# A change to a kernel

A Trainium2 kernel in raw Bass. Each change is traced through the code before it is run; then its result is given, and at the end why.

## The inputs

From the reference program:

~~~python
kernel_name = 'mk_gnn_preln_d1_gnn_r8_7be8d4'
_drawn_inputs = setup_inputs
def setup_inputs(seed: int=0):
    np.random.seed(seed)
    _w = jnp.asarray
    def _rec_inputs():
        import jax
        import jax.numpy as jnp
        _gk = jax.random.key(seed)
        x = -0.0006008 + 1.001 * jax.random.normal(jax.random.fold_in(_gk, 1), (6250, 256), jnp.float32)
        _s = jax.random.randint(jax.random.fold_in(_gk, 2), (100000,), 0, 6250, jnp.int32)
        _d = jax.random.randint(jax.random.fold_in(_gk, 3), (100000,), 0, 6250, jnp.int32)
        _loop = jnp.arange(6250, dtype=jnp.int32)
        src = jnp.concatenate([_s, _d, _loop])
        dst = jnp.concatenate([_d, _s, _loop])
        _o = jnp.argsort(dst, stable=True)
        src = src[_o]
        dst = dst[_o]
        edge_attr_64 = 0.000151818 + 1.00006 * jax.random.normal(jax.random.fold_in(_gk, 12), (206250, 64), jnp.float32)
        return (x, src, dst, edge_attr_64)
    x, src, dst, edge_attr_64 = _rec_inputs()
    def _L0_gnn_setup():
        import jax, jax.numpy as jnp
        import numpy as np
        N_NODES = 1250
        N_EDGES = 40000
        HIDDEN = 256
        N_RBF = 64
        key = jax.random.key(seed)
        k = jax.random.split(key, 8)
        h = jax.random.normal(k[0], (N_NODES, HIDDEN), dtype=jnp.float32)
        i = jax.random.randint(k[1], (N_EDGES,), 0, N_NODES)
        j = jax.random.randint(k[2], (N_EDGES,), 0, N_NODES)
        rbf = jax.random.normal(k[3], (N_EDGES, N_RBF), dtype=jnp.float32)
        s1 = 1.0 / np.sqrt(HIDDEN + N_RBF)
        s2 = 1.0 / np.sqrt(HIDDEN)
        W1 = jax.random.uniform(k[4], (HIDDEN + N_RBF, HIDDEN), minval=-s1, maxval=s1, dtype=jnp.float32)
        b1 = jax.random.uniform(k[5], (HIDDEN,), minval=-s1, maxval=s1, dtype=jnp.float32)
        W2 = jax.random.uniform(k[6], (HIDDEN, HIDDEN), minval=-s2, maxval=s2, dtype=jnp.float32)
        b2 = jax.random.uniform(k[7], (HIDDEN,), minval=-s2, maxval=s2, dtype=jnp.float32)
        return {'h': h, 'i': i, 'j': j, 'rbf': rbf, 'W1': W1, 'b1': b1, 'W2': W2, 'b2': b2}
    _L0_gnn_all = _L0_gnn_setup()
    _L0_gnn_in = {k: v for k, v in _L0_gnn_all.items() if k in ('W1', 'b1', 'W2', 'b2')}
    del _L0_gnn_all
    return {'x': x, 'src': src, 'dst': dst, 'edge_attr_64': edge_attr_64, 'L0_gnn_W1': _L0_gnn_in['W1'], 'L0_gnn_b1': _L0_gnn_in['b1'], 'L0_gnn_W2': _L0_gnn_in['W2'], 'L0_gnn_b2': _L0_gnn_in['b2']}
def setup_inputs(seed=0):
    import zlib
    import numpy as np
    out = dict(_drawn_inputs(seed))
    spreads = {}
    factors = {}
    for name, (base, spread) in spreads.items():
        noise = np.random.default_rng([zlib.crc32(name.encode()), seed]).standard_normal(out[name].shape)
        drawn = base * np.exp(spread * noise) if base else spread * noise
        out[name] = jnp.asarray(drawn.astype(out[name].dtype))
    for name, factor in factors.items():
        out[name] = (out[name] * factor).astype(out[name].dtype)
    return out
~~~

## The kernel

This version passes the check below. Parts that the changes do not touch are left out, as marked.

~~~python
import concourse.bass as bass
from concourse import mybir
from contextlib import ExitStack
P = 128
def gnn_layer_kernel(nc, x, src, dst, rbf, w1, b1, w2, b2, out):
    F32, I32, BF16 = mybir.dt.float32, mybir.dt.int32, mybir.dt.bfloat16
    ALU, ACT, AX = mybir.AluOpType, mybir.ActivationFunctionType, mybir.AxisListType
    ds = bass.ds
    N, C = x.shape
    E, R = rbf.shape
    KC = C // P
    NB = -(-N // P)
    NF = N // P
    NR = N - NF * P
    CB = 7
    EPS = 1e-5
    G = 4
    GE = G * P
    GROUPS = -(-E // GE)
    LAST = GROUPS - 1
    OLD = GROUPS * GE - E
    GT = -(-GROUPS // P)
    GL = GROUPS - (GT - 1) * P
    WN = P - R
    assert NR > 0 and NB % CB == 0 and NB % 2 == 1 and GROUPS % 2 == 1 and 0 < OLD < GE
    K = 4
    assert K == G
    W = C + 4
    Q = 8
    QB = P // Q
    V = W + Q
    NT = (NB + 1) * P
    ZR = NT // P // 2
    FAR = 2 * P
    p_dram = nc.dram_tensor("p_rows", (NB * P, C), F32).ap()
    tables = [nc.dram_tensor(f"table{k}", (NT, W), F32).ap() for k in range(K)]
    ends_dram = nc.dram_tensor("ends", (GT * P, 2), F32).ap()
    halves_dram = nc.dram_tensor("src_halves", (GT * P, 2, GE), BF16).ap()
# ... lines 39 to 41 left out
    with ctx:
        def sb(name, shape, dt=F32):
            return ctx.enter_context(nc.sbuf_tensor(name, shape, dt))
        def ps(name, shape, dt=F32):
            return ctx.enter_context(nc.psum_tensor(name, shape, dt))
        def sem(name):
            return ctx.enter_context(nc.semaphore(name))
        def sems(name, n):
            return [sem(f"{name}{i}") for i in range(n)]
        ident = sb("ident", [P, P])
        ones2 = sb("ones2", [2, P], BF16)
        w1a = sb("w1a", [P, KC, C])
        w2s = sb("w2s", [P, KC, C])
        b1b = sb("b1b", [P, C])
        b2b = sb("b2b", [P, C])
        zero = sb("zero", [P, ZR * W])
        bits = sb("bits", [P, Q])
        belowf = sb("belowf", [P, Q])
        below = sb("below", [P, Q], I32)
# ... lines 61 to 67 left out
        mom = sb("mom", [P, 4, NB])
        rstd = sb("rstd", [P, NB])
        nmr = sb("nmr", [P, NB])
        hs = sb("hs", [P, 2, C])
        hT = sb("hT", [P, 2, KC, P])
        prow = sb("prow", [P, 2, C])
        src_rows = sb("src_rows", [P, GT, GE], I32)
        dst_rows = sb("dst_rows", [P, GT, GE], I32)
        src_f = sb("src_f", [P, GT, GE])
# ... lines 77 to 101 left out
        shifted = sb("shifted", [P, G])
        rows = sb("rows", [P, 2, G], I32)
        dst_index = sb("dst_index", [P, 2, G], I32)
        slots = 2 * G * C
        assert 2 * slots + 2 * K * W <= ZR * W
        gathered_rows = zero[:, 0:slots].rearrange("p (s j c) -> p s j c", s=2, j=G)
        pre = zero[:, slots:2 * slots].rearrange("p (s j c) -> p s j c", s=2, j=G)
        tabs = zero[:, 2 * slots:2 * slots + 2 * K * W].rearrange("p (s k w) -> p s k w", s=2, k=K)
        pair = sb("pair", [P, 2, K // 2, W])
        cnt = sb("cnt", [P, 2, 1])
        sT, base, outs = hT, hs, prow
        ps_t = ps("ps_t", [P, G, P])
        ps_b = ps("ps_b", [P, G, P])
        ps_z = ps("ps_z", [P, G, C])
        ps_s = ps("ps_s", [P, G, 512])
        consts_in, consts_done, pool_step = sem("consts_in"), sem("consts_done"), sem("pool_step")
        pool_turn, sp_turn, dve_step, dve_misc = sem("pool_turn"), sem("sp_turn"), sem("dve_step"), sem("dve_misc")
        zero_ready, tables_zero, pad_ready = sem("zero_ready"), sem("tables_zero"), sem("pad_ready")
        rows_clear, ends_in, ends_ready, ends_out = sem("rows_clear"), sem("ends_in"), sem("ends_ready"), sem("ends_out")
        spans_in, general_ready, halves_ready, halves_out = (
            sem("spans_in"), sem("general_ready"), sem("halves_ready"), sem("halves_out"))
        line_ready, cols_ps, cols_sb = sem("line_ready"), sem("cols_ps"), sem("cols_sb")
        x_in, stats_ready = sem("x_in"), sem("stats_ready")
        var_ready, std_ready, norm_ready = sem("var_ready"), sem("std_ready"), sem("norm_ready")
        h_ready, h_added, hT_ps, hT_sb = sem("h_ready"), sem("h_added"), sem("hT_ps"), sem("hT_sb")
        p_ps, p_sb, p_out = sem("p_ps"), sem("p_sb"), sems("p_out", 2)
        rbf_in, window_in, line_in = sems("rbf_in", 2), sems("window_in", 2), sems("line_in", 2)
        onehot_ready, lhs_ps, lhs_sb = sem("onehot_ready"), sem("lhs_ps"), sem("lhs_sb")
        z_ps, silu_ready, bcast_ps, same_ready = sem("z_ps"), sem("silu_ready"), sem("bcast_ps"), sem("same_ready")
        sums_ps, sums_sb, lead_step, rows_ready = sem("sums_ps"), sem("sums_sb"), sem("lead_step"), sem("rows_ready")
        scattered = sems("scattered", K)
        index_ready, gathered, pre_ready = sem("index_ready"), sems("gathered", 2), sem("pre_ready")
        tabs_in, out_done = sems("tabs_in", 2), sems("out_done", 2)
        pair_ready, sT_ps, sT_sb, agg_ps = sem("pair_ready"), sem("sT_ps"), sem("sT_sb"), sem("agg_ps")
        cnt_ready, base_ready, out_ready = sem("cnt_ready"), sem("base_ready"), sem("out_ready")
        block = ctx.enter_context(nc.Block())
        def over_blocks(eng, step):
            step(0, 0, 0, P, True)
            step(1, 0, 1, P, True)
            with eng.Fori(1, NF // 2) as q:
                step(q * 2, q, 0, P, False)
                step(q * 2 + 1, q, 1, P, False)
            step(NB - 1, NF // 2, 0, NR, False)
        def over_turns(eng, turn):
            turn(0, 0, 0)
            turn(1, 0, 1)
            with eng.Fori(1, LAST // 2 - 1) as q:
                turn(q * 2, q, 0)
                turn(q * 2 + 1, q, 1)
            for t in range(LAST - 2, LAST + 2):
                turn(t, t // 2, t % 2)
        def known(t):
            return isinstance(t, int)
        def exists(g):
            return not known(g) or 0 <= g <= LAST
        def before(g):
            return not known(g) or g >= 2
        @block.sync
        def _(sp):
            sp.wait_ge(rows_clear, 2)
            full = (GT - 1) * P
# ... lines 163 to 178 left out
            sp.dma_start(all_ends[:, :, :].rearrange("p g k -> p (g k)"),
                         ends_dram.rearrange("g k -> (g k)").partition_broadcast(P)).then_inc(spans_in, 16)
            sp.wait_ge(halves_ready, 2)
            sp.dma_start(halves_dram.rearrange("(t r) h c -> r t h c", r=P), halves[:, :, :, :]).then_inc(halves_out, 16)
            def store_p(b, q, s, n, first):
                sp.wait_ge(p_sb, b + 1)
                sp.sem_inc(sp_turn)
                sp.dma_start(p_dram[ds(b * P, P), :], prow[:, s, :]).then_inc(p_out[s], 16)
            over_blocks(sp, store_p)
            sp.wait_ge(halves_out, 16)
            sp.wait_ge(p_out[0], 16 * (NB // 2 + 1))
            sp.wait_ge(p_out[1], 16 * (NB // 2))
            sp.wait_ge(line_ready, 1)
            def load_rbf(g, q, s):
                if before(g):
                    sp.wait_ge(lhs_ps, g - 1)
                    sp.sem_inc(sp_turn)
                r = rbf_last if known(g) and g == LAST else rbf_groups[ds(g, 1)].rearrange("a p j r -> (a p) j r")
                sp.dma_start(feats[:, s, :, 0:R], r).then_inc(rbf_in[s], 16)
            def load_window(g, q, s):
                if before(g):
                    sp.wait_ge(z_ps, g - 1)
                    sp.sem_inc(sp_turn)
                first = sp.value_load(base_words[0:1, ds(g, 1)], min_val=0, max_val=NB * P - WN)
                sp.dma_start(rhs[R:P, s, :], p_dram[ds(first, WN), :]).then_inc(window_in[s], 16)
            def load_line(g, q, s):
                if before(g):
                    sp.wait_ge(bcast_ps, g - 1)
                    sp.sem_inc(sp_turn)
                sp.dma_start(src_line[:, s, :], halves_dram[ds(g, 1)].rearrange("a h c -> (a h) c")
                             ).then_inc(line_in[s], 16)
            def loads(t, q, s):
                if known(t) and t == 0:
                    load_rbf(0, 0, 0)
                if exists(t + 1):
                    load_rbf(t + 1, q + s, 1 - s)
                if exists(t):
                    load_window(t, q, s)
                    load_line(t, q, s)
            over_turns(sp, loads)
            for k in range(K):
                sp.wait_ge(scattered[k], 16 * GROUPS)
            def load_tables(b, q, s, n, first):
                if not first:
                    sp.wait_ge(pair_ready, b - 1)
                    sp.sem_inc(sp_turn)
                for k in range(K):
                    sp.dma_start(tabs[:, s, k, :], tables[k][ds(b * P, P), :]).then_inc(tabs_in[s], 16)
            over_blocks(sp, load_tables)
        @block.gpsimd
        def _(pool):
            steps = [0]
            def step(ins):
                steps[0] += 1
                ins.then_inc(pool_step, 1)
                pool.wait_ge(pool_step, steps[0])
# ... lines 235 to 265 left out
            for s in range(2):
                pool.memset(act_rows[:, s, :, C + 1:W], 0.0)
                pool.memset(act_rows[:, s, :, C:C + 1], 1.0)
                for j in range(G):
                    last = pool.tensor_copy(act_rows[:, s, j, W:V], bits[:, :])
            last.then_inc(consts_done, 1)
            def add_h(b, q, s, n, first):
                pool.wait_ge(h_ready, b + 1)
                pool.tensor_tensor(xh[:, ds(b, 1), :].rearrange("p a c -> p (a c)"),
                                   xh[:, ds(b, 1), :].rearrange("p a c -> p (a c)"), hs[:, s, :],
                                   ALU.add).then_inc(h_added, 1)
            over_blocks(pool, add_h)
            def scatter(g, q, s):
                pool.wait_ge(rows_ready, g + 1)
                pool.sem_inc(pool_turn)
                for j in range(G):
                    if not (known(g) and g == 0):
                        pool.wait_ge(scattered[j], 16 * g)
                        pool.sem_inc(pool_turn)
                    pool.indirect_dma_start(tables[j][:, :], bass.IndirectOffsetOnAxis(rows[:, s, j:j + 1], 0),
                                            sums[:, s, j, 0:W], None, compute_op=ALU.add
                                            ).then_inc(scattered[j], 16)
            def gather(g, q, s):
                pool.wait_ge(index_ready, g + 1)
                if before(g):
                    pool.sem_inc(pool_turn)
                    pool.wait_ge(pre_ready, g - 1)
                pool.sem_inc(pool_turn)
                for j in range(G):
                    pool.indirect_dma_start(gathered_rows[:, s, j, :], None, p_dram[:, :],
                                            bass.IndirectOffsetOnAxis(dst_index[:, s, j:j + 1], 0)
                                            ).then_inc(gathered[s], 16)
            pool.wait_ge(tables_zero, 16 * K * NT // (ZR * P))
            pool.wait_ge(p_out[0], 16 * (NB // 2 + 1))
            pool.wait_ge(p_out[1], 16 * (NB // 2))
            pool.wait_ge(general_ready, 1)
            flag = pool.value_load(general[0:1, 0:1], min_val=0, max_val=1)
            with pool.If(flag):
                def with_gather(t, q, s):
                    if exists(t):
                        gather(t, q, s)
                    if exists(t - 1):
                        scatter(t - 1, q - 1 + s, 1 - s)
                over_turns(pool, with_gather)
            with pool.Else():
                def scatter_only(t, q, s):
                    if exists(t - 1):
                        scatter(t - 1, q - 1 + s, 1 - s)
                over_turns(pool, scatter_only)
            def store(b, q, s, n, first):
                pool.wait_ge(out_ready, b + 1)
                pool.dma_start(out[ds(b * P, n), :], outs[0:n, s, :]).then_inc(out_done[s], 16)
            over_blocks(pool, store)
            pool.wait_ge(out_done[0], 16 * (NB // 2 + 1))
            pool.wait_ge(out_done[1], 16 * (NB // 2))
        @block.scalar
        def _(act):
            for a, b in ((w1a[:, :, :], w1[0:C, :].rearrange("(k p) c -> p k c", p=P)),
                         (rhs[0:R, 0, :], w1[C:C + R, :]), (rhs[0:R, 1, :], w1[C:C + R, :]),
                         (w2s[:, :, :], w2.rearrange("(k p) c -> p k c", p=P)),
                         (b1b[:, :], b1.partition_broadcast(P)), (b2b[:, :], b2.partition_broadcast(P))):
                act.dma_start(a, b).then_inc(consts_in, 16)
            act.wait_ge(x_in, 16 * (NB // CB + 1))
            act.wait_ge(zero_ready, 1)
            for k in range(K):
                for lo in range(0, NT, ZR * P):
                    act.dma_start(tables[k][lo:lo + ZR * P, :].rearrange("(p r) w -> p (r w)", p=P),
                                  zero[:, :]).then_inc(tables_zero, 16)
            act.wait_ge(var_ready, 1)
            act.activation(rstd[:, :], mom[:, 3, :], ACT.Sqrt).then_inc(std_ready, 1)
            act.wait_ge(norm_ready, 1)
            def make_h(b, q, s, n, first):
                if not first:
                    act.wait_ge(hT_ps, b - 1)
                    act.wait_ge(h_added, b - 1)
                bb = ds(b, 1)
                act.activation(hs[:, s, :], xh[:, bb, :].rearrange("p a c -> p (a c)"), ACT.Relu,
                               bias=nmr[:, bb], scale=rstd[:, bb]).then_inc(h_ready, 1)
            over_blocks(act, make_h)
            def copy_lhs(g, q, s):
                act.wait_ge(lhs_ps, g + 1)
                if before(g):
                    act.wait_ge(z_ps, g - 1)
                act.activation(lhs[:, s, :], ps_t[:, :, :].rearrange("p a b -> p (a b)"),
                               ACT.Copy).then_inc(lhs_sb, 1)
            def silu(g, q, s, gathers):
                act.wait_ge(pre_ready if gathers else z_ps, g + 1)
                if before(g):
                    act.wait_ge(sums_ps, 2 * g - 2)
                act.activation(act_rows[:, s, :, 0:C], pre[:, s, :, :] if gathers else ps_z[:, :, :],
                               ACT.Silu).then_inc(silu_ready, 1)
            def turns(gathers):
                def turn(t, q, s):
                    if known(t) and t == 0:
                        copy_lhs(0, 0, 0)
                    if exists(t + 1):
                        copy_lhs(t + 1, q + s, 1 - s)
                    if exists(t):
                        silu(t, q, s, gathers)
                over_turns(act, turn)
            act.wait_ge(consts_done, 2)
            act.wait_ge(general_ready, 1)
            flag = act.value_load(general[0:1, 0:1], min_val=0, max_val=1)
            with act.If(flag):
                turns(True)
            with act.Else():
                turns(False)
            def copy_sT(b, q, s, n, first):
                act.wait_ge(sT_ps, b + 1)
                if not first:
                    act.wait_ge(agg_ps, b - 1)
                act.activation(sT[:, s, :, :], ps_t[:, 2 * s:2 * s + 2, :], ACT.Copy).then_inc(sT_sb, 1)
            over_blocks(act, copy_sT)
        @block.tensor
        def _(pe):
            pe.wait_ge(consts_done, 1)
            pe.wait_ge(consts_in, 16 * 6)
            for n, (rows_, t) in enumerate([(r, t) for r in (src_f, dst_f) for t in range(GT)]):
# ... lines 384 to 388 left out
                for j in range(G):
                    last = pe.transpose(bank[:, j, :], rows_[:, t, :].rearrange("r (p j) -> r j p", j=G)[:, j, :],
                                        ident[:, :])
                last.then_inc(cols_ps, 1)
            def node(b, q, s, n, first):
                pe.wait_ge(h_ready, b + 1)
                if not first:
                    pe.wait_ge(hT_sb, b - 1)
                for k in range(KC):
                    last = pe.transpose(ps_s[:, s, k * P:(k + 1) * P], hs[:, s, k * P:(k + 1) * P], ident[:, :])
                last.then_inc(hT_ps, 1)
                pe.wait_ge(hT_sb, b + 1)
                if not first:
                    pe.wait_ge(p_sb, b - 1)
                for k in range(KC):
                    last = pe.matmul(ps_s[:, 2 + s, 0:C], hT[:, s, k, :], w1a[:, k, :],
                                     start=(k == 0), stop=(k == KC - 1))
                last.then_inc(p_ps, 1)
            over_blocks(pe, node)
            pe.wait_ge(p_sb, NB)
            pe.wait_ge(cols_sb, 2 * GT)
            pe.wait_ge(consts_done, 2)
            def transpose(g, q, s):
                pe.wait_ge(rbf_in[s], 16 * (q + 1))
                pe.wait_ge(onehot_ready, g + 1)
                if not (known(g) and g == 0):
                    pe.wait_ge(lhs_sb, g)
                for j in range(G):
                    last = pe.transpose(ps_t[:, j, :], feats[:, s, j, :], ident[:, :])
                last.then_inc(lhs_ps, 1)
            def product(g, q, s):
                pe.wait_ge(lhs_sb, g + 1)
                pe.wait_ge(window_in[s], 16 * (q + 1))
                if not (known(g) and g == 0):
                    pe.wait_ge(silu_ready, g)
                for j in range(G):
                    last = pe.matmul(ps_z[:, j, :], lhs[:, s, j * P:(j + 1) * P], rhs[:, s, :],
                                     start=True, stop=True)
                last.then_inc(z_ps, 1)
            def broadcast(g, q, s):
                pe.wait_ge(line_in[s], 16 * (q + 1))
                if not (known(g) and g == 0):
                    pe.wait_ge(same_ready, g)
                pe.matmul(ps_b[:, :, :].rearrange("p a b -> p (a b)"), ones2[:, :], src_line[:, s, :],
                          start=True, stop=True).then_inc(bcast_ps, 1)
# ... lines 434 to 443 left out
            def turn(t, q, s):
                if known(t) and t == 0:
                    transpose(0, 0, 0)
                if exists(t + 1):
                    transpose(t + 1, q + s, 1 - s)
                if exists(t):
                    product(t, q, s)
                    broadcast(t, q, s)
                if exists(t - 1):
                    sum_same(t - 1, q - 1 + s, 1 - s)
            over_turns(pe, turn)
            pe.wait_ge(sums_sb, 2 * GROUPS)
            def finish(b, q, s, n, first):
                pe.wait_ge(pair_ready, b + 1)
                if not first:
                    pe.wait_ge(sT_sb, b - 1)
                for k in range(KC):
                    for i in range(K // 2):
                        last = pe.matmul(ps_t[:, 2 * s + k, :], pair[:, s, i, k * P:(k + 1) * P], ident[:, :],
                                         start=(i == 0), stop=(i == K // 2 - 1))
                last.then_inc(sT_ps, 1)
                pe.wait_ge(sT_sb, b + 1)
                if not first:
                    pe.wait_ge(out_ready, b - 1)
                for k in range(KC):
                    last = pe.matmul(ps_s[:, s, 0:C], sT[:, s, k, :], w2s[:, k, :],
                                     start=(k == 0), stop=(k == KC - 1))
                last.then_inc(agg_ps, 1)
            over_blocks(pe, finish)
        @block.vector
        def _(dve):
            steps = [0]
            def chain(ins):
                steps[0] += 1
                ins.then_inc(dve_step, 1)
                dve.wait_ge(dve_step, steps[0])
# ... lines 480 to 541 left out
            dve.scalar_tensor_tensor(out=nmr[:, :], in0=mom[:, 0, :], scalar=-0.5, in1=rstd[:, :],
                                     op0=ALU.mult, op1=ALU.mult).then_inc(norm_ready, 1)
            dve.wait_ge(consts_in, 16 * 6)
            def node(b, q, s, n, first):
                dve.wait_ge(hT_ps, b + 1)
                if not first:
                    dve.wait_ge(p_ps, b - 1)
                dve.tensor_copy(hT[:, s, :, :].rearrange("p k n -> p (k n)"),
                                ps_s[:, s, 0:C]).then_inc(hT_sb, 1)
                dve.wait_ge(p_ps, b + 1)
                if not first:
                    dve.wait_ge(p_out[s], 16 * q)
                dve.tensor_tensor(prow[:, s, :], ps_s[:, 2 + s, 0:C], b1b[:, :], ALU.add).then_inc(p_sb, 1)
            over_blocks(dve, node)
            dve.wait_ge(consts_done, 2)
            def onehot(g, q, s):
                if before(g):
                    dve.wait_ge(lhs_ps, g - 1)
                dve.tensor_tensor(feats[:, s, :, R:R + WN],
                                  window_col[:, :].unsqueeze(1).to_broadcast([P, G, WN]),
                                  dst_cols[:, ds(g * G, G)].unsqueeze(2).to_broadcast([P, G, WN]),
                                  ALU.is_equal).then_inc(onehot_ready, 1)
            def equal_src(g, q, s):
                dve.wait_ge(bcast_ps, g + 1)
                if before(g):
                    dve.wait_ge(sums_ps, 2 * g - 2)
                dve.tensor_tensor(same[:, s, :, :], ps_b[:, :, :],
                                  src_cols[:, ds(g * G, G)].unsqueeze(2).to_broadcast([P, G, P]),
                                  ALU.is_equal).then_inc(same_ready, 1)
            def copy_sums(g, q, s):
                if before(g):
                    for k in range(K):
                        dve.wait_ge(scattered[k], 16 * (g - 1))
                for i in range(2):
                    dve.wait_ge(sums_ps, 2 * g + i + 1)
                    dve.tensor_copy(sums[:, s, 2 * i:2 * i + 2, :],
                                    ps_s[:, 2 * i:2 * i + 2, 0:V]).then_inc(sums_sb, 1)
            def leading_rows(g, q, s):
                def link(ins, n):
                    ins.then_inc(lead_step, 1)
                    dve.wait_ge(lead_step, 4 * g + n)
# ... lines 583 to 590 left out
            def index(g, q, s):
                dve.tensor_scalar(dst_index[:, s, :], dst_cols[:, ds(g * G, G)], float(-FAR), None,
                                  ALU.add).then_inc(index_ready, 1)
            def add_gathered(g, q, s):
                dve.wait_ge(gathered[s], 16 * G * (q + 1))
                dve.wait_ge(z_ps, g + 1)
                if before(g):
                    dve.wait_ge(silu_ready, g - 1)
                dve.tensor_tensor(pre[:, s, :, :], ps_z[:, :, :], gathered_rows[:, s, :, :],
                                  ALU.add).then_inc(pre_ready, 1)
            def turns(gathers):
                def turn(t, q, s):
                    if known(t) and t == 0:
                        onehot(0, 0, 0)
                        onehot(1, 0, 1)
                        if gathers:
                            index(0, 0, 0)
                    if gathers and exists(t + 1):
                        index(t + 1, q + s, 1 - s)
                    if exists(t + 2):
                        onehot(t + 2, q + 1, s)
                    if exists(t):
                        equal_src(t, q, s)
                    if exists(t - 1):
                        copy_sums(t - 1, q - 1 + s, 1 - s)
                        leading_rows(t - 1, q - 1 + s, 1 - s)
                    if gathers and exists(t):
                        add_gathered(t, q, s)
                over_turns(dve, turn)
            flag = dve.value_load(general[0:1, 0:1], min_val=0, max_val=1)
            with dve.If(flag):
                turns(True)
            with dve.Else():
                turns(False)
            dve.wait_ge(h_added, NB)
            def finish(b, q, s, n, first):
                dve.wait_ge(tabs_in[s], 16 * K * (q + 1))
                if not first:
                    dve.wait_ge(sT_ps, b - 1)
                dve.tensor_tensor(pair[:, s, :, :], tabs[:, s, 0:K // 2, :], tabs[:, s, K // 2:K, :],
                                  ALU.add).then_inc(pair_ready, 1)
                dve.wait_ge(pair_ready, b + 1)
                dve.tensor_tensor(cnt[:, s, :], pair[:, s, 0, C:C + 1], pair[:, s, 1, C:C + 1],
                                  ALU.add).then_inc(cnt_ready, 1)
                dve.wait_ge(cnt_ready, b + 1)
                dve.scalar_tensor_tensor(out=base[:, s, :], in0=b2b[:, :], scalar=cnt[:, s, :],
                                         in1=xh[:, ds(b, 1), :].rearrange("p a c -> p (a c)"),
                                         op0=ALU.mult, op1=ALU.add).then_inc(base_ready, 1)
                dve.wait_ge(base_ready, b + 1)
                dve.wait_ge(agg_ps, b + 1)
                if not first:
                    dve.wait_ge(out_done[s], 16 * q)
                dve.tensor_tensor(outs[:, s, :], ps_s[:, s, 0:C], base[:, s, :], ALU.add).then_inc(out_ready, 1)
            over_blocks(dve, finish)
_INS = ['x', 'src', 'dst', 'edge_attr_64', 'L0_gnn_W1', 'L0_gnn_b1', 'L0_gnn_W2', 'L0_gnn_b2']
_OUTS = [((6250, 256), 'float32')]
def kernel(**inputs):
# ... lines 648 to 653 left out
    for name in _INS:
        a = _np.ascontiguousarray(inputs[name])
        arrays[f"in_{name}_dram"] = a
        args.append(nc.dram_tensor(f"in_{name}_dram", a.shape, _mybir.dt.from_np(a.dtype), kind="ExternalInput").ap())
    for i, (shape, dtype) in enumerate(_OUTS):
        dt = _mybir.dt.from_np(_np.dtype(dtype))
        args.append(nc.dram_tensor(f"out_{i}_dram", shape, dt, kind="ExternalOutput").ap())
# ... lines 661 to 664 left out
~~~

## The check

Each version is built for the chip and then run in the instruction-level simulator with its race detector on. The run must end, and the outputs must be finite and agree with the reference within bounds. A version can fail by a data race, a semaphore race, a deadlock, NaN or inf, wrong values, a read of memory that it has not written, or a refusal by the build. The simulator fills memory that was never written with NaN and refuses most reads of bytes that still belong to an earlier tile. The race detector takes semaphore waits and drains, with what follows from them, as order. Queue order serves between TensorE's matmuls and transposes, except in the row-tile case below; on another engine it does not order a compute instruction's write after an earlier compute instruction's read, whatever the distance. It also counts as data races, when nothing orders them, two engines on one PSUM bank and 32-partition quadrant, reads included; two matmuls from different row tiles of one tiling mode into one bank and quadrant; and two Pool instructions in which different Q7 cores both read or both write the same 16 partitions, the cores being counted from each operand's start partition. A wait on an engine's compute instruction covers its earlier compute instructions. Most reads of SBUF or PSUM bytes last written under another tensor's name are refused, padding included.

## Change 1, to the kernel above

~~~diff
--- before.py
+++ after.py
@@ -30,7 +30,9 @@
     QB = P // Q
     V = W + Q
     NT = (NB + 1) * P
-    ZR = NT // P // 2
+    ZR = NT // P // 5
+    assert ZR * P * 5 == NT
+    U = 4
     FAR = 2 * P
     p_dram = nc.dram_tensor("p_rows", (NB * P, C), F32).ap()
     tables = [nc.dram_tensor(f"table{k}", (NT, W), F32).ap() for k in range(K)]
@@ -54,7 +56,8 @@
         w2s = sb("w2s", [P, KC, C])
         b1b = sb("b1b", [P, C])
         b2b = sb("b2b", [P, C])
-        zero = sb("zero", [P, ZR * W])
+        area = sb("area", [P, max(4 * G * C, U * K * W, ZR * W)])
+        zero = area[:, 0:ZR * W]
         bits = sb("bits", [P, Q])
         belowf = sb("belowf", [P, Q])
         below = sb("below", [P, Q], I32)
@@ -68,9 +71,9 @@
         mom = sb("mom", [P, 4, NB])
         rstd = sb("rstd", [P, NB])
         nmr = sb("nmr", [P, NB])
-        hs = sb("hs", [P, 2, C])
-        hT = sb("hT", [P, 2, KC, P])
-        prow = sb("prow", [P, 2, C])
+        hs = sb("hs", [P, U, C])
+        hT = sb("hT", [P, U, KC, P])
+        prow = sb("prow", [P, U, C])
         src_rows = sb("src_rows", [P, GT, GE], I32)
         dst_rows = sb("dst_rows", [P, GT, GE], I32)
         src_f = sb("src_f", [P, GT, GE])
@@ -102,18 +105,19 @@
         shifted = sb("shifted", [P, G])
         rows = sb("rows", [P, 2, G], I32)
         dst_index = sb("dst_index", [P, 2, G], I32)
-        slots = 2 * G * C
-        assert 2 * slots + 2 * K * W <= ZR * W
-        gathered_rows = zero[:, 0:slots].rearrange("p (s j c) -> p s j c", s=2, j=G)
-        pre = zero[:, slots:2 * slots].rearrange("p (s j c) -> p s j c", s=2, j=G)
-        tabs = zero[:, 2 * slots:2 * slots + 2 * K * W].rearrange("p (s k w) -> p s k w", s=2, k=K)
-        pair = sb("pair", [P, 2, K // 2, W])
-        cnt = sb("cnt", [P, 2, 1])
-        sT, base, outs = hT, hs, prow
+        gathered_rows = area[:, 0:2 * G * C].rearrange("p (s j c) -> p s j c", s=2, j=G)
+        pre = area[:, 2 * G * C:4 * G * C].rearrange("p (s j c) -> p s j c", s=2, j=G)
+        tabs = area[:, 0:U * K * W].rearrange("p (s k w) -> p s k w", s=U, k=K)
+        pair = sb("pair", [P, U, K // 2, W])
+        cnt = sb("cnt", [P, U, 1])
+        base = hs
         ps_t = ps("ps_t", [P, G, P])
         ps_b = ps("ps_b", [P, G, P])
         ps_z = ps("ps_z", [P, G, C])
         ps_s = ps("ps_s", [P, G, 512])
+        ps_n = [x.rearrange("p a b -> p (a b)")
+                for x in (ps_t[:, :, :], ps_b[:, :, :], ps_z[:, 0:2, :], ps_z[:, 2:4, :])]
+        assert U == len(ps_n) == G
         consts_in, consts_done, pool_step = sem("consts_in"), sem("consts_done"), sem("pool_step")
         pool_turn, sp_turn, dve_step, dve_misc = sem("pool_turn"), sem("sp_turn"), sem("dve_step"), sem("dve_misc")
         zero_ready, tables_zero, pad_ready = sem("zero_ready"), sem("tables_zero"), sem("pad_ready")
@@ -124,38 +128,45 @@
         x_in, stats_ready = sem("x_in"), sem("stats_ready")
         var_ready, std_ready, norm_ready = sem("var_ready"), sem("std_ready"), sem("norm_ready")
         h_ready, h_added, hT_ps, hT_sb = sem("h_ready"), sem("h_added"), sem("hT_ps"), sem("hT_sb")
-        p_ps, p_sb, p_out = sem("p_ps"), sem("p_sb"), sems("p_out", 2)
+        p_ps, p_sb, p_out = sem("p_ps"), sem("p_sb"), sems("p_out", U)
         rbf_in, window_in, line_in = sems("rbf_in", 2), sems("window_in", 2), sems("line_in", 2)
         onehot_ready, lhs_ps, lhs_sb = sem("onehot_ready"), sem("lhs_ps"), sem("lhs_sb")
         z_ps, silu_ready, bcast_ps, same_ready = sem("z_ps"), sem("silu_ready"), sem("bcast_ps"), sem("same_ready")
         sums_ps, sums_sb, lead_step, rows_ready = sem("sums_ps"), sem("sums_sb"), sem("lead_step"), sem("rows_ready")
         scattered = sems("scattered", K)
         index_ready, gathered, pre_ready = sem("index_ready"), sems("gathered", 2), sem("pre_ready")
-        tabs_in, out_done = sems("tabs_in", 2), sems("out_done", 2)
+        tabs_in, out_done = sems("tabs_in", U), sems("out_done", U)
         pair_ready, sT_ps, sT_sb, agg_ps = sem("pair_ready"), sem("sT_ps"), sem("sT_sb"), sem("agg_ps")
         cnt_ready, base_ready, out_ready = sem("cnt_ready"), sem("base_ready"), sem("out_ready")
         block = ctx.enter_context(nc.Block())
-        def over_blocks(eng, step):
-            step(0, 0, 0, P, True)
-            step(1, 0, 1, P, True)
-            with eng.Fori(1, NF // 2) as q:
-                step(q * 2, q, 0, P, False)
-                step(q * 2 + 1, q, 1, P, False)
-            step(NB - 1, NF // 2, 0, NR, False)
+        def over(eng, turn, n, whole, end):
+            for t in range(n):
+                turn(t, 0, t)
+            with eng.Fori(1, whole // n) as q:
+                for s in range(n):
+                    turn(q * n + s, q, s)
+            for t in range(whole // n * n, end):
+                turn(t, t // n, t % n)
+        def over_blocks(eng, turn, behind=0):
+            over(eng, turn, U, NF, NB + behind)
         def over_turns(eng, turn):
-            turn(0, 0, 0)
-            turn(1, 0, 1)
-            with eng.Fori(1, LAST // 2 - 1) as q:
-                turn(q * 2, q, 0)
-                turn(q * 2 + 1, q, 1)
-            for t in range(LAST - 2, LAST + 2):
-                turn(t, t // 2, t % 2)
+            over(eng, turn, 2, LAST - 2, LAST + 2)
         def known(t):
             return isinstance(t, int)
-        def exists(g):
-            return not known(g) or 0 <= g <= LAST
+        def stage(do, n, count, t, q, s, d, *more):
+            if not known(t) or 0 <= t + d < count:
+                do(t + d, q + (s + d) // n, (s + d) % n, *more)
+        def block_stage(do, t, q, s, d=0):
+            stage(do, U, NB, t, q, s, d)
+        def group_stage(do, t, q, s, d, *more):
+            stage(do, 2, GROUPS, t, q, s, d, *more)
         def before(g):
             return not known(g) or g >= 2
+        def refills(b):
+            return not known(b) or b >= U
+        def rows_of(b):
+            return NR if known(b) and b == NB - 1 else P
+        PER_SLOT = [len(range(s, NB, U)) for s in range(U)]
         @block.sync
         def _(sp):
             sp.wait_ge(rows_clear, 2)
@@ -180,14 +191,14 @@
                          ends_dram.rearrange("g k -> (g k)").partition_broadcast(P)).then_inc(spans_in, 16)
             sp.wait_ge(halves_ready, 2)
             sp.dma_start(halves_dram.rearrange("(t r) h c -> r t h c", r=P), halves[:, :, :, :]).then_inc(halves_out, 16)
-            def store_p(b, q, s, n, first):
+            def store_p(b, q, s):
                 sp.wait_ge(p_sb, b + 1)
                 sp.sem_inc(sp_turn)
                 sp.dma_start(p_dram[ds(b * P, P), :], prow[:, s, :]).then_inc(p_out[s], 16)
             over_blocks(sp, store_p)
             sp.wait_ge(halves_out, 16)
-            sp.wait_ge(p_out[0], 16 * (NB // 2 + 1))
-            sp.wait_ge(p_out[1], 16 * (NB // 2))
+            for s in range(U):
+                sp.wait_ge(p_out[s], 16 * PER_SLOT[s])
             sp.wait_ge(line_ready, 1)
             def load_rbf(g, q, s):
                 if before(g):
@@ -210,17 +221,15 @@
             def loads(t, q, s):
                 if known(t) and t == 0:
                     load_rbf(0, 0, 0)
-                if exists(t + 1):
-                    load_rbf(t + 1, q + s, 1 - s)
-                if exists(t):
-                    load_window(t, q, s)
-                    load_line(t, q, s)
+                group_stage(load_rbf, t, q, s, 1)
+                group_stage(load_window, t, q, s, 0)
+                group_stage(load_line, t, q, s, 0)
             over_turns(sp, loads)
             for k in range(K):
                 sp.wait_ge(scattered[k], 16 * GROUPS)
-            def load_tables(b, q, s, n, first):
-                if not first:
-                    sp.wait_ge(pair_ready, b - 1)
+            def load_tables(b, q, s):
+                if refills(b):
+                    sp.wait_ge(pair_ready, b - U + 1)
                     sp.sem_inc(sp_turn)
                 for k in range(K):
                     sp.dma_start(tabs[:, s, k, :], tables[k][ds(b * P, P), :]).then_inc(tabs_in[s], 16)
@@ -269,7 +278,7 @@
                 for j in range(G):
                     last = pool.tensor_copy(act_rows[:, s, j, W:V], bits[:, :])
             last.then_inc(consts_done, 1)
-            def add_h(b, q, s, n, first):
+            def add_h(b, q, s):
                 pool.wait_ge(h_ready, b + 1)
                 pool.tensor_tensor(xh[:, ds(b, 1), :].rearrange("p a c -> p (a c)"),
                                    xh[:, ds(b, 1), :].rearrange("p a c -> p (a c)"), hs[:, s, :],
@@ -296,28 +305,26 @@
                                             bass.IndirectOffsetOnAxis(dst_index[:, s, j:j + 1], 0)
                                             ).then_inc(gathered[s], 16)
             pool.wait_ge(tables_zero, 16 * K * NT // (ZR * P))
-            pool.wait_ge(p_out[0], 16 * (NB // 2 + 1))
-            pool.wait_ge(p_out[1], 16 * (NB // 2))
+            for s in range(U):
+                pool.wait_ge(p_out[s], 16 * PER_SLOT[s])
             pool.wait_ge(general_ready, 1)
             flag = pool.value_load(general[0:1, 0:1], min_val=0, max_val=1)
             with pool.If(flag):
                 def with_gather(t, q, s):
-                    if exists(t):
-                        gather(t, q, s)
-                    if exists(t - 1):
-                        scatter(t - 1, q - 1 + s, 1 - s)
+                    group_stage(gather, t, q, s, 0)
+                    group_stage(scatter, t, q, s, -1)
                 over_turns(pool, with_gather)
             with pool.Else():
                 def scatter_only(t, q, s):
-                    if exists(t - 1):
-                        scatter(t - 1, q - 1 + s, 1 - s)
+                    group_stage(scatter, t, q, s, -1)
                 over_turns(pool, scatter_only)
-            def store(b, q, s, n, first):
+            def store(b, q, s):
                 pool.wait_ge(out_ready, b + 1)
-                pool.dma_start(out[ds(b * P, n), :], outs[0:n, s, :]).then_inc(out_done[s], 16)
+                n = rows_of(b)
+                pool.dma_start(out[ds(b * P, n), :], prow[0:n, s, :]).then_inc(out_done[s], 16)
             over_blocks(pool, store)
-            pool.wait_ge(out_done[0], 16 * (NB // 2 + 1))
-            pool.wait_ge(out_done[1], 16 * (NB // 2))
+            for s in range(U):
+                pool.wait_ge(out_done[s], 16 * PER_SLOT[s])
         @block.scalar
         def _(act):
             for a, b in ((w1a[:, :, :], w1[0:C, :].rearrange("(k p) c -> p k c", p=P)),
@@ -325,7 +332,7 @@
                          (w2s[:, :, :], w2.rearrange("(k p) c -> p k c", p=P)),
                          (b1b[:, :], b1.partition_broadcast(P)), (b2b[:, :], b2.partition_broadcast(P))):
                 act.dma_start(a, b).then_inc(consts_in, 16)
-            act.wait_ge(x_in, 16 * (NB // CB + 1))
+            act.wait_ge(spans_in, 16)
             act.wait_ge(zero_ready, 1)
             for k in range(K):
                 for lo in range(0, NT, ZR * P):
@@ -334,14 +341,23 @@
             act.wait_ge(var_ready, 1)
             act.activation(rstd[:, :], mom[:, 3, :], ACT.Sqrt).then_inc(std_ready, 1)
             act.wait_ge(norm_ready, 1)
-            def make_h(b, q, s, n, first):
-                if not first:
-                    act.wait_ge(hT_ps, b - 1)
-                    act.wait_ge(h_added, b - 1)
+            def make_h(b, q, s):
+                if refills(b):
+                    act.wait_ge(hT_ps, b - U + 1)
+                    act.wait_ge(h_added, b - U + 1)
                 bb = ds(b, 1)
                 act.activation(hs[:, s, :], xh[:, bb, :].rearrange("p a c -> p (a c)"), ACT.Relu,
                                bias=nmr[:, bb], scale=rstd[:, bb]).then_inc(h_ready, 1)
-            over_blocks(act, make_h)
+            def copy_hT(b, q, s):
+                act.wait_ge(hT_ps, b + 1)
+                if refills(b):
+                    act.wait_ge(p_ps, b - U + 1)
+                act.activation(hT[:, s, :, :].rearrange("p k n -> p (k n)"), ps_n[s][:, 0:C],
+                               ACT.Copy).then_inc(hT_sb, 1)
+            def node(t, q, s):
+                block_stage(make_h, t, q, s)
+                block_stage(copy_hT, t, q, s, -1)
+            over_blocks(act, node, 1)
             def copy_lhs(g, q, s):
                 act.wait_ge(lhs_ps, g + 1)
                 if before(g):
@@ -358,10 +374,8 @@
                 def turn(t, q, s):
                     if known(t) and t == 0:
                         copy_lhs(0, 0, 0)
-                    if exists(t + 1):
-                        copy_lhs(t + 1, q + s, 1 - s)
-                    if exists(t):
-                        silu(t, q, s, gathers)
+                    group_stage(copy_lhs, t, q, s, 1)
+                    group_stage(silu, t, q, s, 0, gathers)
                 over_turns(act, turn)
             act.wait_ge(consts_done, 2)
             act.wait_ge(general_ready, 1)
@@ -370,11 +384,12 @@
                 turns(True)
             with act.Else():
                 turns(False)
-            def copy_sT(b, q, s, n, first):
+            def copy_sT(b, q, s):
                 act.wait_ge(sT_ps, b + 1)
-                if not first:
-                    act.wait_ge(agg_ps, b - 1)
-                act.activation(sT[:, s, :, :], ps_t[:, 2 * s:2 * s + 2, :], ACT.Copy).then_inc(sT_sb, 1)
+                if refills(b):
+                    act.wait_ge(agg_ps, b - U + 1)
+                act.activation(hT[:, s, :, :].rearrange("p k n -> p (k n)"), ps_n[s][:, 0:C],
+                               ACT.Copy).then_inc(sT_sb, 1)
             over_blocks(act, copy_sT)
         @block.tensor
         def _(pe):
@@ -390,23 +405,27 @@
                     last = pe.transpose(bank[:, j, :], rows_[:, t, :].rearrange("r (p j) -> r j p", j=G)[:, j, :],
                                         ident[:, :])
                 last.then_inc(cols_ps, 1)
-            def node(b, q, s, n, first):
+            pe.wait_ge(cols_sb, 2 * GT)
+            def transpose_h(b, q, s):
                 pe.wait_ge(h_ready, b + 1)
-                if not first:
-                    pe.wait_ge(hT_sb, b - 1)
+                if refills(b):
+                    pe.wait_ge(hT_sb, b - U + 1)
                 for k in range(KC):
-                    last = pe.transpose(ps_s[:, s, k * P:(k + 1) * P], hs[:, s, k * P:(k + 1) * P], ident[:, :])
+                    last = pe.transpose(ps_n[s][:, k * P:(k + 1) * P], hs[:, s, k * P:(k + 1) * P], ident[:, :])
                 last.then_inc(hT_ps, 1)
+            def product_h(b, q, s):
                 pe.wait_ge(hT_sb, b + 1)
-                if not first:
-                    pe.wait_ge(p_sb, b - 1)
+                if refills(b):
+                    pe.wait_ge(p_sb, b - U + 1)
                 for k in range(KC):
-                    last = pe.matmul(ps_s[:, 2 + s, 0:C], hT[:, s, k, :], w1a[:, k, :],
+                    last = pe.matmul(ps_s[:, s, 0:C], hT[:, s, k, :], w1a[:, k, :],
                                      start=(k == 0), stop=(k == KC - 1))
                 last.then_inc(p_ps, 1)
-            over_blocks(pe, node)
+            def node(t, q, s):
+                block_stage(transpose_h, t, q, s)
+                block_stage(product_h, t, q, s, -1)
+            over_blocks(pe, node, 1)
             pe.wait_ge(p_sb, NB)
-            pe.wait_ge(cols_sb, 2 * GT)
             pe.wait_ge(consts_done, 2)
             def transpose(g, q, s):
                 pe.wait_ge(rbf_in[s], 16 * (q + 1))
@@ -444,32 +463,33 @@
             def turn(t, q, s):
                 if known(t) and t == 0:
                     transpose(0, 0, 0)
-                if exists(t + 1):
-                    transpose(t + 1, q + s, 1 - s)
-                if exists(t):
-                    product(t, q, s)
-                    broadcast(t, q, s)
-                if exists(t - 1):
-                    sum_same(t - 1, q - 1 + s, 1 - s)
+                group_stage(transpose, t, q, s, 1)
+                group_stage(product, t, q, s, 0)
+                group_stage(broadcast, t, q, s, 0)
+                group_stage(sum_same, t, q, s, -1)
             over_turns(pe, turn)
             pe.wait_ge(sums_sb, 2 * GROUPS)
-            def finish(b, q, s, n, first):
+            def transpose_sums(b, q, s):
                 pe.wait_ge(pair_ready, b + 1)
-                if not first:
-                    pe.wait_ge(sT_sb, b - 1)
+                if refills(b):
+                    pe.wait_ge(sT_sb, b - U + 1)
                 for k in range(KC):
                     for i in range(K // 2):
-                        last = pe.matmul(ps_t[:, 2 * s + k, :], pair[:, s, i, k * P:(k + 1) * P], ident[:, :],
-                                         start=(i == 0), stop=(i == K // 2 - 1))
+                        last = pe.matmul(ps_n[s][:, k * P:(k + 1) * P], pair[:, s, i, k * P:(k + 1) * P],
+                                         ident[:, :], start=(i == 0), stop=(i == K // 2 - 1))
                 last.then_inc(sT_ps, 1)
+            def product_sums(b, q, s):
                 pe.wait_ge(sT_sb, b + 1)
-                if not first:
-                    pe.wait_ge(out_ready, b - 1)
+                if refills(b):
+                    pe.wait_ge(out_ready, b - U + 1)
                 for k in range(KC):
-                    last = pe.matmul(ps_s[:, s, 0:C], sT[:, s, k, :], w2s[:, k, :],
+                    last = pe.matmul(ps_s[:, s, 0:C], hT[:, s, k, :], w2s[:, k, :],
                                      start=(k == 0), stop=(k == KC - 1))
                 last.then_inc(agg_ps, 1)
-            over_blocks(pe, finish)
+            def finish(t, q, s):
+                block_stage(transpose_sums, t, q, s)
+                block_stage(product_sums, t, q, s, -1)
+            over_blocks(pe, finish, 1)
         @block.vector
         def _(dve):
             steps = [0]
@@ -542,17 +562,12 @@
             dve.scalar_tensor_tensor(out=nmr[:, :], in0=mom[:, 0, :], scalar=-0.5, in1=rstd[:, :],
                                      op0=ALU.mult, op1=ALU.mult).then_inc(norm_ready, 1)
             dve.wait_ge(consts_in, 16 * 6)
-            def node(b, q, s, n, first):
-                dve.wait_ge(hT_ps, b + 1)
-                if not first:
-                    dve.wait_ge(p_ps, b - 1)
-                dve.tensor_copy(hT[:, s, :, :].rearrange("p k n -> p (k n)"),
-                                ps_s[:, s, 0:C]).then_inc(hT_sb, 1)
+            def add_b1(b, q, s):
                 dve.wait_ge(p_ps, b + 1)
-                if not first:
+                if refills(b):
                     dve.wait_ge(p_out[s], 16 * q)
-                dve.tensor_tensor(prow[:, s, :], ps_s[:, 2 + s, 0:C], b1b[:, :], ALU.add).then_inc(p_sb, 1)
-            over_blocks(dve, node)
+                dve.tensor_tensor(prow[:, s, :], ps_s[:, s, 0:C], b1b[:, :], ALU.add).then_inc(p_sb, 1)
+            over_blocks(dve, add_b1)
             dve.wait_ge(consts_done, 2)
             def onehot(g, q, s):
                 if before(g):
@@ -569,10 +584,10 @@
                                   src_cols[:, ds(g * G, G)].unsqueeze(2).to_broadcast([P, G, P]),
                                   ALU.is_equal).then_inc(same_ready, 1)
             def copy_sums(g, q, s):
-                if before(g):
-                    for k in range(K):
-                        dve.wait_ge(scattered[k], 16 * (g - 1))
                 for i in range(2):
+                    if before(g):
+                        dve.wait_ge(scattered[2 * i], 16 * (g - 1))
+                        dve.wait_ge(scattered[2 * i + 1], 16 * (g - 1))
                     dve.wait_ge(sums_ps, 2 * g + i + 1)
                     dve.tensor_copy(sums[:, s, 2 * i:2 * i + 2, :],
                                     ps_s[:, 2 * i:2 * i + 2, 0:V]).then_inc(sums_sb, 1)
@@ -605,17 +620,14 @@
                         onehot(1, 0, 1)
                         if gathers:
                             index(0, 0, 0)
-                    if gathers and exists(t + 1):
-                        index(t + 1, q + s, 1 - s)
-                    if exists(t + 2):
-                        onehot(t + 2, q + 1, s)
-                    if exists(t):
-                        equal_src(t, q, s)
-                    if exists(t - 1):
-                        copy_sums(t - 1, q - 1 + s, 1 - s)
-                        leading_rows(t - 1, q - 1 + s, 1 - s)
-                    if gathers and exists(t):
-                        add_gathered(t, q, s)
+                    if gathers:
+                        group_stage(index, t, q, s, 1)
+                    group_stage(onehot, t, q, s, 2)
+                    group_stage(equal_src, t, q, s, 0)
+                    group_stage(copy_sums, t, q, s, -1)
+                    group_stage(leading_rows, t, q, s, -1)
+                    if gathers:
+                        group_stage(add_gathered, t, q, s, 0)
                 over_turns(dve, turn)
             flag = dve.value_load(general[0:1, 0:1], min_val=0, max_val=1)
             with dve.If(flag):
@@ -623,25 +635,31 @@
             with dve.Else():
                 turns(False)
             dve.wait_ge(h_added, NB)
-            def finish(b, q, s, n, first):
+            def add_tables(b, q, s):
                 dve.wait_ge(tabs_in[s], 16 * K * (q + 1))
-                if not first:
-                    dve.wait_ge(sT_ps, b - 1)
+                if refills(b):
+                    dve.wait_ge(sT_ps, b - U + 1)
                 dve.tensor_tensor(pair[:, s, :, :], tabs[:, s, 0:K // 2, :], tabs[:, s, K // 2:K, :],
                                   ALU.add).then_inc(pair_ready, 1)
                 dve.wait_ge(pair_ready, b + 1)
                 dve.tensor_tensor(cnt[:, s, :], pair[:, s, 0, C:C + 1], pair[:, s, 1, C:C + 1],
                                   ALU.add).then_inc(cnt_ready, 1)
+            def add_b2(b, q, s):
                 dve.wait_ge(cnt_ready, b + 1)
                 dve.scalar_tensor_tensor(out=base[:, s, :], in0=b2b[:, :], scalar=cnt[:, s, :],
                                          in1=xh[:, ds(b, 1), :].rearrange("p a c -> p (a c)"),
                                          op0=ALU.mult, op1=ALU.add).then_inc(base_ready, 1)
+            def add_up(b, q, s):
                 dve.wait_ge(base_ready, b + 1)
                 dve.wait_ge(agg_ps, b + 1)
-                if not first:
+                if refills(b):
                     dve.wait_ge(out_done[s], 16 * q)
-                dve.tensor_tensor(outs[:, s, :], ps_s[:, s, 0:C], base[:, s, :], ALU.add).then_inc(out_ready, 1)
-            over_blocks(dve, finish)
+                dve.tensor_tensor(prow[:, s, :], ps_s[:, s, 0:C], base[:, s, :], ALU.add).then_inc(out_ready, 1)
+            def finish(t, q, s):
+                block_stage(add_tables, t, q, s)
+                block_stage(add_b2, t, q, s, -1)
+                block_stage(add_up, t, q, s, -2)
+            over_blocks(dve, finish, 2)
 _INS = ['x', 'src', 'dst', 'edge_attr_64', 'L0_gnn_W1', 'L0_gnn_b1', 'L0_gnn_W2', 'L0_gnn_b2']
 _OUTS = [((6250, 256), 'float32')]
 def kernel(**inputs):
~~~

### Trace

1. Hunks in order.
- `ZR` becomes 50//5 = 10; `U = 4`.
- `zero` becomes a view of the new `area`, max(4096, 4·4·260 = 4160, 2600) = 4160 fp32.
- `hs`, `hT`, `prow` get 4 slots.
- `gathered_rows` = `area[0:2048]`, `pre` = `area[2048:4096]`, `tabs` = `area[0:4160]`; `pair`, `cnt` get 4 slots; `ps_n` = `ps_t`, `ps_b` and two halves of `ps_z`.
- `p_out`, `tabs_in`, `out_done` get 4 semaphores; new `over`, `stage`, `refills`, `PER_SLOT`.
- SP: `p_out` counts; `load_tables` waits `pair_ready >= b-3`.
- Pool: counts per slot; the store reads `prow`.
- ACT: waits `spans_in` instead of `x_in`; gains `copy_hT`; `copy_sT` reads `ps_n[s]`.
- PE: `cols_sb` wait moves up; node and finish split into lagged stages; products go to `ps_s[:, s]`.
- DVE: `add_b1` only; `copy_sums` waits split; finish split into three stages.

2. Loop bounds. NB = 49, NF = 48, GROUPS = 403, LAST = 402. `over_blocks`: t = 0..3 static, `Fori(1, 12)` gives 4..47, tail 48..48+behind. `PER_SLOT` = [13, 12, 12, 12], sum 49. `over_turns`: whole = 400, `Fori(1, 200)` gives 2..399, tail 400..403, equal to the old `Fori(1, 402//2-1)` and `range(400, 404)`. Stage arithmetic with n = 2: d=1 gives q+s and 1-s; d=-1 gives q-1+s and 1-s; d=2 gives q+1 and s. All match the old calls.

3. Does `refills` misfire on a lagged stage in the loop? At symbolic t = 4, d = -1, b = 3 and `refills` is true: waits become `p_ps >= 0`, `p_sb >= 0`, `out_ready >= 0`, met at once. With d = -2: t = 4 gives b = 2, q' = 0, slot 2, `out_done[2] >= 0`; t = 5 gives b = 3, slot 3, q' = 0; t = 6 gives b = 4, slot 0, q' = 1, `out_done[0] >= 16`, the store of block 0. No threshold is negative. `rows_of(48)` is reached with a known t, n = 106.

4. Space. `zero` shrinks from 26000 to 16640 bytes (-9360); `hs`, `hT`, `prow` add 6144, `pair` 4160, `cnt` 8: net +952 bytes per partition. The total cannot be formed, since allocation lines are left out. PSUM sizes are unchanged: 1+1+2+4 banks. `ps_z[:, 0:2]` is 2 KiB, so each `ps_n[s]` is one whole bank. Six semaphores are added.

5. Zero fill. 5 DMAs per table of 1280 rows, 20 in all, `tables_zero` reaches 320; Pool waits 16·4·6400//1280 = 320. Is `area` overwritten while it is a source? Gathers follow that wait on Pool; `pre` is written after `gathered[s]`; `tabs` loads follow `scattered[k] >= 16*GROUPS`, and scatters follow the same wait. The memset of `zero` is left out; ACT keeps `zero_ready`.

6. The swap of `x_in` for `spans_in`. SP increments `spans_in` before `store_p`. Could the `ends` chain need ACT's later work, the Sqrt? The DVE lines between are left out, so no cycle is shown. The printed increment is one DMA of 16; whether lines 163 to 178 also increment `spans_in` is not printed. ACT's read of `xh` in `make_h` now rests on `var_ready` and `norm_ready` from DVE, whose statistics come from the loaded x; those DVE waits are left out.

7. `tabs` now overlaps `gathered_rows` and `pre`. Final scatter 402 waits `rows_ready >= 403`, from DVE after `copy_sums(402)`, which waits `sums_ps`; `sum_same` (left out) consumes `act_rows`, written by `silu(402)`, the last reader of `pre`. `add_gathered(402)` runs in turn 402, before `leading_rows(402)` in turn 403 on DVE, so that increment covers it. Same tensor name `area`, so no ownership refusal.

8. Node phase, banks. `transpose_h(b)` writes `ps_n[s]` after `hT_sb >= b-3` (ACT's read of block b-4) and, first, `cols_sb >= 2*GT`. `copy_hT(b)` waits `hT_ps >= b+1` and `p_ps >= b-3` (PE's read of `hT` slot). `product_h(b)` waits `hT_sb >= b+1` and `p_sb >= b-3` before rewriting bank `ps_s[:, s]`. `make_h(b)` waits `hT_ps` and `h_added` for b-4. `add_b1` waits `p_out[s] >= 16*q`, e.g. b = 48: 192, twelve stores of slot 0. ACT reading PSUM by Copy is legal. Order ACT make(0), make(1), copy(0); PE trans(0), trans(1), prod(0): each wait is met by earlier work, no cycle.

9. Node to group phase. `pe.wait_ge(p_sb, NB)` follows `p_ps` 49, after `hT_sb` 49, so all ACT reads of `ps_t`, `ps_b`, `ps_z` and DVE reads of `ps_s` precede the group writes.

10. Group to finish phase. `transpose_sums` now writes `ps_b` and `ps_z`. PE waits `sums_sb >= 806`: this DVE increment comes after `equal_src(402)` and `add_gathered(402)`, covering them. ACT's `silu(402)` read of `ps_z` precedes it through `sum_same` and `sums_ps`. ACT's `copy_sT` writes `hT`, last read by PE in the node phase, covered by `sT_ps`. Two accumulation groups in one bank: k = 0 start and add finish before k = 1 starts; the Trainium skill's PSUM page states that the start flag clears bits, not data, and matmuls complete in program order, so columns 0:128 survive.

11. `copy_sums`: half i writes `sums[:, s, 2i:2i+2]`, read by scatters j = 2i, 2i+1 of group g-2; `16*(g-1)` covers these. After both halves all four are waited, before `leading_rows` rewrites `rows`.

12. Finish on DVE. `pair` slot rewrite at b: PE's read is covered by `sT_ps >= b-3`. DVE's own `cnt` read of `pair(b-4)`: `add_b2(b-4)` waited `cnt_ready >= b-3` in turn b-3. `cnt` slot rewrite at b against `add_b2(b-4)`: `add_up(b-4)` waited `base_ready >= b-3` in turn b-2. 

13. `base` slot rewrite: `add_b2(b)` in turn b+1 against the read by `add_up(b-4)` in turn b-2. Queue order does not count here. Is there a wait? `add_up(b)` waits `agg_ps >= b+1`, and `product_sums(b)` waited `out_ready >= b-3`, but that comes in turn b+2, too late. Earlier: `add_tables(b+1)` in turn b+1 waits `pair_ready >= b+2` on DVE's own compute instruction, issued after `add_up(b-4)`; a wait on an engine's compute instruction covers its earlier compute instructions. That closes it. First writes of `base` follow `h_added >= NB`; PE's and ACT's use of `hs` is covered via `p_ps` 49.

14. `prow` in finish: first writes against `p_out` DMAs. Pool waited all `p_out`, then scattered; SP waited `scattered`, loaded `tabs`; DVE waited `tabs_in`. Refills wait `out_done[s]`. `load_tables(b)` waits `pair_ready >= b-3`. Progress: `product_sums(b)` needs `add_up(b-4)` from DVE turn b-2, whose needs are PE turns up to b-3; no cycle.

15. Semaphore counts: `tabs_in[s]` batches are issued only after DVE consumed the previous batch, `p_out[s]` and `out_done[s]` stores only after DVE's wait on the previous count passed, via `p_sb` and `out_ready`.

16. No fault appears in the printed lines. The riskiest new access is the `base` rewrite of step 13, closed by `dve.wait_ge(pair_ready, b + 1)`. Residual risks are the unprinted uses of `spans_in` and the 952-byte growth. The forecast is a pass.

Verdict before the run: it passes the check (chance of passing: 77 in 100).

### Result

The version passed the check.

## Why change 1 passed

A near version failed with a data race:

~~~text
PsumBankConflict: PSUM bank conflict (core 0): PE WRITE(ps_s) and the earlier DVE READ(ps_s) both use PSUM bank 4, partitions 0-31, and nothing orders them: the earlier instruction is DVE instruction #98 and engine PE is only synchronized with DVE instructions through #97.
Prior Instruction I-2149 : DVE TensorTensor wait:S[p_ps]>=1 out=[dt.float32@prow_set:[[1024, 128], [1, 256]]] in=[dt.float32@ps_s_set+256:[[2048, 128], [1, 256]], dt.float32@b1b_set:[[256, 128], [1, 256]]] op=AluOpType.add  update:S[p_sb]++1
[cut]
~~~

From that version to this one (the hunks that bear on the fault; 5 others are left out):

~~~diff
--- before.py
+++ after.py
@@ -116,4 +116,7 @@
         ps_z = ps("ps_z", [P, G, C])
         ps_s = ps("ps_s", [P, G, 512])
+        ps_n = [x.rearrange("p a b -> p (a b)")
+                for x in (ps_t[:, :, :], ps_b[:, :, :], ps_z[:, 0:2, :], ps_z[:, 2:4, :])]
+        assert U == len(ps_n) == G
         consts_in, consts_done, pool_step = sem("consts_in"), sem("consts_done"), sem("pool_step")
         pool_turn, sp_turn, dve_step, dve_misc = sem("pool_turn"), sem("sp_turn"), sem("dve_step"), sem("dve_misc")
@@ -350,5 +353,5 @@
                 if refills(b):
                     act.wait_ge(p_ps, b - U + 1)
-                act.activation(hT[:, s, :, :].rearrange("p k n -> p (k n)"), ps_s[:, s, 0:C],
+                act.activation(hT[:, s, :, :].rearrange("p k n -> p (k n)"), ps_n[s][:, 0:C],
                                ACT.Copy).then_inc(hT_sb, 1)
             def node(t, q, s):
@@ -403,4 +406,5 @@
                                         ident[:, :])
                 last.then_inc(cols_ps, 1)
+            pe.wait_ge(cols_sb, 2 * GT)
             def transpose_h(b, q, s):
                 pe.wait_ge(h_ready, b + 1)
@@ -408,5 +412,5 @@
                     pe.wait_ge(hT_sb, b - U + 1)
                 for k in range(KC):
-                    last = pe.transpose(ps_s[:, s, k * P:(k + 1) * P], hs[:, s, k * P:(k + 1) * P], ident[:, :])
+                    last = pe.transpose(ps_n[s][:, k * P:(k + 1) * P], hs[:, s, k * P:(k + 1) * P], ident[:, :])
                 last.then_inc(hT_ps, 1)
             def product_h(b, q, s):
@@ -415,5 +419,5 @@
                     pe.wait_ge(p_sb, b - U + 1)
                 for k in range(KC):
-                    last = pe.matmul(ps_s[:, s, C:2 * C], hT[:, s, k, :], w1a[:, k, :],
+                    last = pe.matmul(ps_s[:, s, 0:C], hT[:, s, k, :], w1a[:, k, :],
                                      start=(k == 0), stop=(k == KC - 1))
                 last.then_inc(p_ps, 1)
@@ -564,5 +567,5 @@
                 if refills(b):
                     dve.wait_ge(p_out[s], 16 * q)
-                dve.tensor_tensor(prow[:, s, :], ps_s[:, s, C:2 * C], b1b[:, :], ALU.add).then_inc(p_sb, 1)
+                dve.tensor_tensor(prow[:, s, :], ps_s[:, s, 0:C], b1b[:, :], ALU.add).then_inc(p_sb, 1)
             over_blocks(dve, add_b1)
             dve.wait_ge(consts_done, 2)
~~~

The exposed place is the PSUM layout of the four-slot pipeline. The rule, from the Trainium skill's PSUM page and the check: two engines on one bank and quadrant need ordering, even at disjoint columns.

The near version put transposes in `ps_s[:, s, 0:C]` and products in `ps_s[:, s, C:2 * C]`, one bank per slot. `transpose_h(4)` rewrites slot 0 after `h_ready >= 5` and `hT_sb >= 1`, which order it after ACT's read of that bank but not after DVE's. PE first waits on `p_sb >= 1` in `product_h(4)`, one turn later. The message names the earlier read: I-2149, waiting `p_ps >= 1`, reading `ps_s_set+256` into `prow`, which is `add_b1(0)`; bank 4 fits 1+1+2 banks before `ps_s`. The PE write is cut from the message. In the printed code `transpose_h(4)` is the one write to that bank left unordered with this read: `product_h(0)` precedes the read through `p_ps`, and `product_h(4)` waits `p_sb >= 1`.

Here `pe.transpose(ps_n[s][:, k * P:(k + 1) * P], ...)` targets `ps_t`, `ps_b` and the halves of `ps_z`, read in this phase by ACT alone and guarded by `hT_sb >= b - U + 1`. Bank `ps_s[:, s]` is written only by `product_h`, after `p_sb >= b - U + 1`. The finish phase repeats this with `sT_sb` and `out_ready`. The earlier `pe.wait_ge(cols_sb, 2 * GT)` likely guards the reuse of banks from the column transposes, whose `bank` is not printed. Chip: not run.

The trace in hindsight. The forecast was right. Step 8 decided it, with step 4's one bank per `ps_n[s]`: each bank has one reader engine and a wait on it. Step 3 holds at "No threshold is negative": at symbolic t = 4 the lagged stages wait on 0, never less. Step 4's sum holds: -9360 + 6144 + 4160 + 8 = 952. Step 13 names a wait that does not exist for b = 48, since `add_tables(49)` is skipped; there `add_b2(48)` waits `cnt_ready >= 49`, on an instruction of turn 48 issued after `add_up(44)`, so the conclusion stands. Steps 5, 6, 7 and the ACT part of step 10 rested on left-out lines (`zero` memset, `spans_in`, `sum_same`, `leading_rows`). The pass settles, for the simulator, the `spans_in` swap and the space growth.

To carry over. When a pipeline is deepened or its stages lagged, list for each PSUM bank every engine that reads it, and check that each TensorE rewrite waits on all of them. Disjoint columns of one bank do not separate a write from another engine's read.
